# A change to a kernel

A Trainium2 kernel in Tile for eight cores. Each change is traced through the code before it is run; then its result is given, and at the end why.

## The inputs

From the reference program:

~~~python
kernel_name = 'mk_conv_preact_d2_conv_nchw768_ffd36f'
def setup_float32(seed: int = 0):
    np.random.seed(seed)
    _w = jnp.asarray
    def _rec_inputs():
        import jax
        import jax.numpy as jnp
        _gk = jax.random.key(0)
        x = -0.0001538 + 1 * jax.random.normal(jax.random.fold_in(_gk, 1), (8, 768, 32, 32), jnp.float32)
        return x
    x = _rec_inputs()
    def _L0_conv_setup():
        import jax, jax.numpy as jnp
        import numpy as np
        NUM_HEADS = 12
        key = jax.random.key(0)
        k1, k2, k3 = jax.random.split(key, 3)
        B, C, H, W = (8, 768, 32, 32)
        x = jax.random.normal(k1, (B, C, H, W), dtype=jnp.float32)
        W_qkv = jax.random.normal(k2, (3 * C, C), dtype=jnp.float32) * C ** (-0.5)
        W_proj = jax.random.normal(k3, (C, C), dtype=jnp.float32) * C ** (-0.5)
        b_proj = jnp.zeros((C,), dtype=jnp.float32)
        return {'x': x, 'W_qkv': W_qkv, 'W_proj': W_proj, 'b_proj': b_proj}
    _L0_conv_all = _L0_conv_setup()
    _L0_conv_in = {k: v for k, v in _L0_conv_all.items() if k in ('W_qkv', 'W_proj', 'b_proj', )}
    del _L0_conv_all
    def _L1_conv_setup():
        import jax, jax.numpy as jnp
        import numpy as np
        K = 7
        PAD = K // 2
        EPS = 1e-12
        def _offsets():
            offs = []
            offs += [(i, i) for i in range(K)]
            offs += [(i, K // 2) for i in range(K)]
            offs += [(i, K - 1 - i) for i in range(K)]
            offs += [(K // 2, i) for i in range(K)]
            return offs
        key = jax.random.key(0)
        k1, k2, k3 = jax.random.split(key, 3)
        B, C, H, W = (8, 768, 64, 64)
        OUT_C = 768
        feature = jax.random.normal(k1, (B, C, H, W), dtype=jnp.float32)
        conv_w = jax.random.normal(k2, (OUT_C, C + 4 * K), dtype=jnp.float32) * 0.02
        conv_b = jax.random.normal(k3, (OUT_C,), dtype=jnp.float32) * 0.02
        return {'feature': feature, 'conv_w': conv_w, 'conv_b': conv_b}
    _L1_conv_all = _L1_conv_setup()
    _L1_conv_in = {k: v for k, v in _L1_conv_all.items() if k in ('conv_w', 'conv_b', )}
    del _L1_conv_all
    return {
        "x": x,
        "L0_conv_W_qkv": _L0_conv_in["W_qkv"],
        "L0_conv_W_proj": _L0_conv_in["W_proj"],
        "L0_conv_b_proj": _L0_conv_in["b_proj"],
        "L1_conv_conv_w": _L1_conv_in["conv_w"],
        "L1_conv_conv_b": _L1_conv_in["conv_b"],
    }
def setup_inputs():
    return {k: jnp.asarray(v).astype(jnp.bfloat16) for k, v in setup_float32(0).items()}
~~~

## The kernel

This version passes the check below.

~~~python
import numpy as np
from contextlib import ExitStack
from functools import partial as F
from concourse import bass, mybir
from concourse.libnrt import PhysicalAddress, logical_to_physical_core_id, get_dma_mask_from_physical
FP32 = mybir.dt.float32
BF16 = mybir.dt.bfloat16
I32 = mybir.dt.int32
AF = mybir.ActivationFunctionType
ALU = mybir.AluOpType
AX = mybir.AxisListType
POOL = mybir.EngineType.Pool
SP = mybir.EngineType.SP
P = 128
T = 6
N = 1024
HN = 512
STRIDES = (33, 32, 31, 1)
PRI = 20000
def input_shard_spec():
    return {"x": (("core_a", "core_b"), None, None, None)}
def _const_tables():
    blk = np.zeros((P, P), np.float32)
    for g in range(32):
        blk[4 * g:4 * g + 4, 4 * g:4 * g + 4] = 0.25
    offs = [(i, i) for i in range(7)] + [(i, 3) for i in range(7)] + [(i, 6 - i) for i in range(7)] + [(3, i) for i in range(7)]
    mask = np.zeros((N, 28), np.float32)
    for k, (r, c) in enumerate(offs):
        for y in range(32):
            for z in range(32):
                if 0 <= y + r - 3 < 32 and 0 <= z + c - 3 < 32:
                    mask[32 * y + z, k] = 1.0
    return np.concatenate([blk, blk * (2.0 / 3.0)], 1).astype(np.float32), np.ascontiguousarray(mask.reshape(2, 4, P, 28).transpose(0, 2, 1, 3))
def kernel(tc, ins, outs):
    nc = tc.nc
    x_d = ins["x"]
    wq_d = ins["L0_conv_W_qkv"]
    wp_d = ins["L0_conv_W_proj"]
    bp_d = ins["L0_conv_b_proj"]
    wc_d = ins["L1_conv_conv_w"]
    bc_d = ins["L1_conv_conv_b"]
    out = outs[0]
    blk_np, mask_np = _const_tables()
    ident_d = nc.inline_tensor(np.eye(P, dtype=np.float32), name="ident_tab")
    blk_d = nc.inline_tensor(blk_np, name="blk_tab")
    mask_d = nc.inline_tensor(mask_np, name="mask_tab")
    gd = [nc.dram_tensor(f"g_band{ph}", [P, 4, 328], BF16) for ph in range(2)]
    rowd = [nc.dram_tensor(f"a_rows{ph}", [3, 2048], BF16) for ph in range(2)]
    rd = [nc.dram_tensor(f"rn_row{ph}", [1, 776], BF16) for ph in range(2)]
    with ExitStack() as ctx:
        const = ctx.enter_context(tc.sbuf_pool(name="const", bufs=1))
        big = ctx.enter_context(tc.sbuf_pool(name="big", bufs=1))
        wrk = ctx.enter_context(tc.sbuf_pool(name="wrk", bufs=2))
        ear_ctx = ctx.enter_context(ExitStack())
        ear = ear_ctx.enter_context(tc.sbuf_pool(name="ear", bufs=1))
        s_sp = nc.sync.partition_id() % 2
        s_act = nc.scalar.partition_id() % 2
        xts = [ear.tile([P, T, N], BF16, name=f"xt{ph}") for ph in range(2)]
        def load_x(ph, engs):
            xv = x_d[ph].rearrange("(p t) h w -> p t (h w)", t=T)
            for t in range(0, T, 2):
                for half in range(2):
                    eng, s = engs[half]
                    off = s * HN if half == 0 else HN - s * HN
                    eng.dma_start(out=xts[ph][:, t:t + 2, HN * half:HN * half + HN], in_=xv[:, t:t + 2, bass.ds(off, HN)])
        load_x(0, [(nc.sync, s_sp), (nc.scalar, s_act)])
        ident = const.tile([P, P], BF16, name="ident")
        nc.gpsimd.dma_start(out=ident[:], in_=ident_d[:, :])
        blk = const.tile([P, 2, P], FP32, name="blk")
        nc.gpsimd.dma_start(out=blk[:].rearrange("p a b -> p (a b)"), in_=blk_d[:, :])
        wraws = []
        def load_wr(hp):
            for w in range(2):
                wr = ear.tile([P, 768], BF16, name=f"wr{hp}_{w}", tag="wr", bufs=6)
                nc.sync.dma_start(out=wr[:], in_=wq_d[bass.ds(s_sp * 384 + (768 * (1 + w) + 128 * hp), 128), :])
                wraws.append(wr)
        for hp in range(3):
            load_wr(hp)
        wpr = ear.tile([P, T, 768], BF16, name="wpr", tag="wraw")
        wpv = wp_d.rearrange("(p t) c -> p t c", t=T)
        nc.sync.dma_start(out=wpr[:, :, 0:384], in_=wpv[:, :, bass.ds(s_sp * 384, 384)])
        nc.sync.dma_start(out=wpr[:, :, 384:768], in_=wpv[:, :, bass.ds(384 - s_sp * 384, 384)])
        load_x(1, [(nc.sync, s_sp), (nc.sync, s_sp)])
        bpr = const.tile([P, T], FP32, name="bpr")
        nc.gpsimd.dma_start(out=bpr[:], in_=bp_d.rearrange("(p t) -> p t", t=T))
        bcr = const.tile([P, T], FP32, name="bcr")
        nc.gpsimd.dma_start(out=bcr[:], in_=bc_d.rearrange("(p t) -> p t", t=T))
        maskt = const.tile([P, 4, 28], FP32, name="maskt")
        nc.sync.dma_start(out=maskt[:].rearrange("p j k -> p (j k)"),
                          in_=mask_d[bass.ds(s_sp, 1), :, :, :].rearrange("o p j k -> (o p) (j k)"))
        ones = const.tile([P, 8], BF16, name="ones")
        nc.vector.memset(ones[:], 1.0)
        for ph in range(2):
            nc.gpsimd.dma_start(out=rd[ph][0:1, 0:8], in_=ones[0:1, :])
        Or = [ear.tile([P, 3, 4, P], BF16, name=f"Or{ph}") for ph in range(2)]
        hl = [big.tile([P, 2, T, 96], BF16, name=f"hl{ph}") for ph in range(2)]
        ed = [big.tile([P, 2, T, 96], BF16, name=f"ed{ph}") for ph in range(2)]
        str_ = [const.tile([P, 2], FP32, name=f"str{ph}") for ph in range(2)]
        Gb = [big.tile([P, 4, 328], BF16, name=f"Gb{ph}") for ph in range(2)]
        for ph in range(2):
            nc.gpsimd.memset(Gb[ph][:, :, 0:4], 0.0)
            nc.gpsimd.memset(Gb[ph][:, :, 324:328], 0.0)
        psW = ctx.enter_context(tc.psum_pool(name="psW", bufs=2))
        ps_ctx = ctx.enter_context(ExitStack())
        psB = ps_ctx.enter_context(tc.psum_pool(name="psB", bufs=1))
        pro_ctx = ctx.enter_context(ExitStack())
        psA = pro_ctx.enter_context(tc.psum_pool(name="psA", bufs=2))
        px = [psW]
        def rsqrt(v, shape, name):
            y = wrk.tile(shape, FP32, name=f"{name}_y", tag=f"rq_y{shape[1]}")
            h = wrk.tile(shape, I32, name=f"{name}_h", tag=f"rq_h{shape[1]}")
            q = wrk.tile(shape, FP32, name=f"{name}_q", tag=f"rq_q{shape[1]}")
            nc.vector.tensor_scalar(out=h[:], in0=v.bitcast(I32), scalar1=1, scalar2=None, op0=ALU.logical_shift_right)
            nc.vector.tensor_scalar(out=y[:].bitcast(I32), in0=h[:], scalar1=-1.0, scalar2=float(0x5f3759df), op0=ALU.mult, op1=ALU.add)
            for _ in range(3):
                nc.vector.tensor_mul(q[:], y[:], y[:])
                nc.vector.scalar_tensor_tensor(out=q[:], in0=q[:], scalar=-0.5, in1=v, op0=ALU.mult, op1=ALU.mult)
                nc.vector.scalar_tensor_tensor(out=y[:], in0=q[:], scalar=1.5, in1=y[:], op0=ALU.add, op1=ALU.mult)
            return y
        mhalf = const.tile([P, 6], FP32, name="mhalf")
        nc.vector.memset(mhalf[:], -0.5)
        def pow_load():
            warm = wrk.tile([P, 1], FP32, name="warm", tag="warm")
            nc.gpsimd.tensor_tensor(out=warm[:], in0=stats[1, 2][0][:, 0, 0:1], in1=mhalf[:, 0:1], op=ALU.mult)
        def group_affine(st, name, pool_pow=False):
            ps = psW.tile([P, 2], FP32, name=f"{name}_ps", tag="w")
            nc.tensor.matmul(ps[:], lhsT=blk[:, 0, :], rhs=st[:], start=True, stop=True)
            mv = wrk.tile([P, 2], FP32, name=f"{name}_mv", tag="ga0")
            nc.vector.tensor_copy(mv[:], ps[:])
            var = wrk.tile([P, 1], FP32, name=f"{name}_var", tag="ga1")
            nc.vector.tensor_mul(var[:], mv[:, 0:1], mv[:, 0:1])
            nc.vector.tensor_sub(var[:], mv[:, 1:2], var[:])
            nc.vector.tensor_scalar(out=var[:], in0=var[:], scalar1=0.0, scalar2=1e-5, op0=ALU.max, op1=ALU.add)
            if pool_pow:
                rstd = wrk.tile([P, 1], FP32, name=f"{name}_rs", tag="ga5")
                nc.gpsimd.tensor_tensor(out=rstd[:], in0=var[:], in1=mhalf[:, 0:1], op=ALU.pow)
            else:
                rstd = rsqrt(var[:], [P, 1], name)
            nmr = wrk.tile([P, 1], FP32, name=f"{name}_nmr", tag="ga4")
            nc.vector.tensor_scalar(out=nmr[:], in0=mv[:, 0:1], scalar1=rstd[:], scalar2=-1.0, op0=ALU.mult, op1=ALU.mult)
            return rstd, nmr
        epst = const.tile([P, 1], FP32, name="epst")
        nc.vector.memset(epst[:], 1e-5)
        def group_affine_act(terms, name):
            ps = psW.tile([P, 2], FP32, name=f"{name}_ps", tag="w")
            for i, (w, st) in enumerate(terms):
                nc.tensor.matmul(ps[:], lhsT=blk[:, w, :], rhs=st, start=(i == 0), stop=(i == len(terms) - 1))
            mv = wrk.tile([P, 2], FP32, name=f"{name}_mv", tag="ga0")
            nc.vector.tensor_copy(mv[:], ps[:])
            nv = wrk.tile([P, 1], FP32, name=f"{name}_nv", tag="ga1")
            nc.vector.scalar_tensor_tensor(out=nv[:], in0=mv[:, 0:1], scalar=mv[:, 0:1], in1=mv[:, 1:2], op0=ALU.mult, op1=ALU.subtract)
            nc.vector.tensor_scalar(out=nv[:], in0=nv[:], scalar1=0.0, scalar2=None, op0=ALU.min)
            std = wrk.tile([P, 1], FP32, name=f"{name}_sd", tag="ga2")
            nc.scalar.activation(std[:], nv[:], AF.Sqrt, bias=epst[:], scale=-1.0)
            rstd = wrk.tile([P, 1], FP32, name=f"{name}_rstd", tag="ga3")
            nc.vector.reciprocal(rstd[:], std[:])
            nmr = wrk.tile([P, 1], FP32, name=f"{name}_nmr", tag="ga4")
            nc.vector.tensor_scalar(out=nmr[:], in0=mv[:, 0:1], scalar1=rstd[:], scalar2=-1.0, op0=ALU.mult, op1=ALU.mult)
            return rstd, nmr
        lastE = []
        bst1 = [const.tile([P, 12, 6], FP32, name=f"bst1_{ph}") for ph in range(2)]
        xns = {}
        gn1 = {}
        def gn1_stat(ph, t):
            for h in range(2):
                nc.vector.bn_stats(out=bst1[ph][:, 2 * t + h, :], in_=xts[ph][:, t, HN * h:HN * h + HN])
        def mean_e2(bst, name):
            mv = wrk.tile([P, 2], FP32, name=f"{name}_m", tag="me0")
            nc.vector.bn_aggr(out=mv[:], in_=bst)
            st = wrk.tile([P, 2], FP32, name=f"{name}_s", tag="me1")
            nc.vector.tensor_copy(st[:, 0:1], mv[:, 0:1])
            nc.vector.scalar_tensor_tensor(out=st[:, 1:2], in0=mv[:, 0:1], scalar=mv[:, 0:1], in1=mv[:, 1:2], op0=ALU.mult, op1=ALU.add)
            return st
        def gn1_affine(ph):
            gn1[ph] = group_affine(mean_e2(bst1[ph][:], "g1b"), f"gn1_{ph}")
        accs = const.tile([P, 4, 2], FP32, name="accs")
        def gn1_first_stats():
            acts = [(1, 0), (1, 1), (3, 0), (5, 1)]
            k = 0
            for t in range(T):
                for h in range(2):
                    sl = slice(HN * h, HN * h + HN)
                    if (t, h) in acts:
                        i = acts.index((t, h))
                        junk = wrk.tile([P, HN], BF16, name="junk", tag="junk")
                        nc.scalar.activation(junk[:], xts[0][:, t, sl], AF.Identity, scale=1.0 / 6144.0, accum_out=accs[:, i, 0:1])
                        junk = wrk.tile([P, HN], BF16, name="junk", tag="junk")
                        nc.scalar.activation(junk[:], xts[0][:, t, sl], AF.Square, scale=6144.0 ** -0.5, accum_out=accs[:, i, 1:2])
                    else:
                        nc.vector.bn_stats(out=bst1[0][:, k, :], in_=xts[0][:, t, sl])
                        k += 1
        def gn1_first_affine():
            st8 = mean_e2(bst1[0][:, 0:8, :], "g1a")
            gn1[0] = group_affine_act([(0, accs[:, i, :]) for i in range(4)] + [(1, st8[:])], "gn1_0")
        def gn1_apply(ph, half):
            if half == 0:
                xns[ph] = ear.tile([P, T, N], BF16, name=f"xn{ph}", tag="xn")
            rstd, nmr = gn1[ph]
            sl = slice(HN * half, HN * half + HN)
            for t in range(T):
                if ph == 0 and t >= 4:
                    nc.scalar.activation(xns[ph][:, t, sl], xts[ph][:, t, sl], AF.Identity, bias=nmr[:], scale=rstd[:])
                else:
                    nc.vector.tensor_scalar(out=xns[ph][:, t, sl], in0=xts[ph][:, t, sl], scalar1=rstd[:], scalar2=nmr[:], op0=ALU.mult, op1=ALU.add)
        wkv = [ear.tile([P, T, 256], BF16, name=f"wkv{hp}") for hp in range(3)]
        def kv_transpose(hp, w, copy):
            wrv = wraws[2 * hp + w][:].rearrange("p (c t) -> p t c", t=T)
            psf = psA.tile([P, 2 * N], BF16, name="wt_ps", tag="ab")
            ps = psf[:, 0:768].rearrange("p (t o) -> p t o", t=T)
            for t in range(T):
                nc.tensor.transpose(ps[:, t, :], wrv[:, t, :], ident[:])
            copy(wkv[hp][:, :, 128 * w:128 * w + 128], ps)
        wpT = ear.tile([P, 6, T, 128], BF16, name="wpT")
        wcT = big.tile([P, T, T, 128], BF16, name="wcT")
        wkT = big.tile([28, T, 128], BF16, name="wkT")
        def p_transpose(j, copy):
            if j < 3:
                psf = psA.tile([P, 2 * N], BF16, name="wt_ps", tag="ab")
            else:
                psf = psW.tile([P, N], BF16, name="wt_ps", tag="w")
            ps = psf[:, 0:768].rearrange("p (t o) -> p t o", t=T)
            for to in range(T):
                nc.tensor.transpose(ps[:, to, :], wpr[:, to, 128 * j:128 * j + 128], ident[:])
            copy(wpT[:, j, :, :], ps)
        wcr_box = []
        def load_wc():
            wcr = ear.tile([P, T, 796], BF16, name="wcr", tag="wraw")
            w = nc.sync.dma_start(out=wcr[:], in_=wc_d.rearrange("(p t) c -> p t c", t=T))
            tc.add_manual_dep(w.ins, row_reads[0, 1].ins.name, mybir.DependencyInfo(mybir.DependencyClass.Sync, mybir.DependencyReason.DATA), reason="row first")
            wcr_box.append(wcr)
        def c_transpose(to):
            wcr = wcr_box[0]
            wv = wcr[:, to, 0:768].rearrange("p (c t) -> p t c", t=T)
            ps = px[0].tile([P, T, 128], BF16, name="wt_ps", tag="w")
            for t in range(T):
                nc.tensor.transpose(ps[:, t, :], wv[:, t, :], ident[:])
            nc.vector.tensor_copy(wcT[:, to, :, :], ps[:])
        def k_transpose():
            wcr = wcr_box[0]
            ps = psW.tile([28, T, 128], BF16, name="wk_ps", tag="w")
            for to in range(T):
                nc.tensor.transpose(ps[:, to, :], wcr[:, to, 768:796], ident[:])
            nc.vector.tensor_copy(wkT[:], ps[:])
        aT = [ear.tile([P, 6, HN], BF16, name=f"aT{ph}") for ph in range(2)]
        x1 = [big.tile([P, T, HN], BF16, name=f"x1_{ph}") for ph in range(2)]
        x1a = x1[1]
        SC = 0.125 / (63.0 * 63.0)
        bsts, vsbs, stats, abs_, Os = {}, {}, {}, {}, {}
        def qkv_unit(ph, hp, j2):
            if j2 == 0:
                bsts[ph, hp] = wrk.tile([P, 8, 4, 6], FP32, name="bst", tag="bst", bufs=3)
                vsbs[ph, hp] = ear.tile([P, 8, 2, 65], BF16, name="vsb", tag="vsb", bufs=3)
                nc.vector.memset(vsbs[ph, hp][:, :, :, 64:65], 1.0)
            bst = bsts[ph, hp]
            ps = px[0].tile([P, 2, 256], FP32, name="qkv_ps", tag="w")
            for jj in range(2):
                j = 2 * j2 + jj
                for t in range(T):
                    nc.tensor.matmul(ps[:, jj, :], lhsT=xns[ph][:, t, 128 * j:128 * j + 128], rhs=wkv[hp][:, t, :], start=(t == 0), stop=(t == T - 1))
            for jj in range(2):
                j = 2 * j2 + jj
                for q in range(4):
                    nc.vector.bn_stats(out=bst[:, j, q, :], in_=ps[:, jj, 64 * q:64 * q + 64])
            if (ph, hp) == (0, 0):
                nc.scalar.copy(vsbs[ph, hp][:, 2 * j2:2 * j2 + 2, :, 0:64], ps[:, :, 128:256].rearrange("p j (h d) -> p j h d", h=2))
            else:
                nc.vector.tensor_copy(
                    vsbs[ph, hp][:, 2 * j2:2 * j2 + 2, :, 0:64],
                    ps[:, :, 128:256].rearrange("p j (h d) -> p j h d", h=2))
        def var_unit(ph, hp):
            bst = bsts[ph, hp]
            dif = wrk.tile([P, 8, 4], FP32, name="dif", tag="dif")
            nc.vector.tensor_sub(dif[:], bst[:, :, :, 1], bst[:, :, :, 4])
            nc.vector.tensor_mul(dif[:], dif[:], dif[:])
            s2 = wrk.tile([P, 8, 4], FP32, name="s2", tag="s2")
            nc.vector.tensor_add(s2[:], bst[:, :, :, 2], bst[:, :, :, 5])
            m2 = wrk.tile([P, 8, 4], FP32, name="m2", tag="m2", bufs=3)
            nc.vector.scalar_tensor_tensor(out=m2[:], in0=dif[:], scalar=16.0, in1=s2[:], op0=ALU.mult, op1=ALU.add)
            bm = wrk.tile([P, 2], FP32, name="bm", tag="bm")
            nc.vector.reduce_max(bm[:], m2[:, :, 0:2].rearrange("p j h -> p h j"), axis=AX.X)
            bg = wrk.tile([P, 2], FP32, name="bg", tag="bg")
            nc.gpsimd.partition_all_reduce(bg[:], bm[:], P, bass.bass_isa.ReduceOp.max)
            av = wrk.tile([P, 2, 8], BF16, name="av", tag="av", bufs=3)
            nc.vector.tensor_copy(av[:], m2[:, :, 2:4].rearrange("p j h -> p h j"))
            bsc = wrk.tile([P, 2, 8], FP32, name="bsc", tag="bsc", bufs=3)
            for h in range(2):
                nc.vector.tensor_scalar(out=bsc[:, h, :], in0=m2[:, :, h], scalar1=bg[:, h:h + 1], scalar2=SC, op0=ALU.subtract, op1=ALU.mult)
            stats[ph, hp] = (bsc, av)
        def ab_unit(ph, hp, h):
            _, av = stats[ph, hp]
            ab = psA.tile([P, N], FP32, name="ab", tag="ab")
            for j in range(8):
                nc.tensor.matmul(ab[:, 128 * j:128 * j + 128], lhsT=av[:, h, j:j + 1].to_broadcast([P, P]), rhs=ident[:], start=True, stop=True)
            abs_[ph, hp, h] = ab[:]
        row_reads = {}
        def ab_row(ph, hp):
            _, av = stats[ph, hp]
            nc.sync.dma_start(out=bass.AP(rowd[ph], 2048 * hp, [[1, P], [128, 16]]), in_=av[:].rearrange("p h j -> p (h j)"))
            abr = ear.tile([P, 2, N], BF16, name="abr", tag="abr", bufs=2)
            row_reads[ph, hp] = nc.sync.dma_start(out=abr[:].rearrange("p h n -> p (h n)"), in_=bass.AP(rowd[ph], 2048 * hp, [[0, P], [1, 2048]]))
            for h in range(2):
                abs_[ph, hp, h] = abr[:, h, :]
        def own_T(ph, hp):
            ps = psW.tile([P, HN], BF16, name="aT_ps", tag="w")
            for j in range(4):
                nc.tensor.transpose(ps[:, 128 * j:128 * j + 128], Os[ph][:, 0, hp, j, :], ident[:])
            nc.vector.tensor_copy(aT[ph][:, hp, :], ps[:])
        def recv_T(ph, hp):
            ps = psW.tile([P, HN], BF16, name="aT_ps", tag="w")
            for j in range(4):
                nc.tensor.transpose(ps[:, 128 * j:128 * j + 128], Or[ph][:, hp, j, :], ident[:])
            nc.vector.tensor_copy(aT[ph][:, 3 + hp, :], ps[:])
        def spread(bg, left):
            n = -(-len(bg) // left)
            for _ in range(n):
                f = bg.pop(0)
                if getattr(f, "func", None) is ab_unit:
                    with tc.high_priority(offset=PRI):
                        f()
                else:
                    f()
        def attn(ph, hp, bg):
            bsc, _ = stats[ph, hp]
            if hp == 0:
                Os[ph] = ear.tile([P, 2, 3, 4, 128], BF16, name="O", tag="O")
            O = Os[ph]
            for h in range(2):
                ab = abs_[ph, hp, h]
                acc = psB.tile([P, 2, 512], FP32, name="acc")
                for t in range(8):
                    with tc.high_priority(offset=PRI):
                        E = wrk.tile([P, N], BF16, name="E", tag="E", bufs=6)
                        lastE[:] = [E]
                        nc.scalar.activation(E[:], ab, AF.Exp, scale=bsc[:, h, t:t + 1])
                        for j in range(8):
                            c0 = 65 * (j % 4)
                            nc.tensor.matmul(acc[:, j // 4, c0:c0 + 65], lhsT=E[:, 128 * j:128 * j + 128], rhs=vsbs[ph, hp][:, t, h, :],
                                             start=(t == 0 and j % 4 == 0), stop=(t == 7), skip_group_check=True)
                    if bg:
                        spread(bg, 16 - 8 * h - t)
                with tc.high_priority(offset=PRI):
                    accv = acc[:, :, 0:260].rearrange("p b (j d) -> p b j d", d=65)
                    rc = wrk.tile([P, 2, 4, 1], FP32, name="rc", tag="rc")
                    nc.vector.reciprocal(rc[:], accv[:, :, :, 64:65])
                    for b in (1, 0):
                        nc.vector.tensor_mul(O[:, b, hp, :, 64 * h:64 * h + 64], accv[:, b, :, 0:64], rc[:, b].to_broadcast([P, 4, 64]))
        def proj_mm(pool, tag, ph, chunks, to):
            ps = pool.tile([P, HN], FP32, name="pj_ps", tag=tag)
            for i, ch in enumerate(chunks):
                nc.tensor.matmul(ps[:], lhsT=wpT[:, ch, to, :], rhs=aT[ph][:, ch, :], start=(i == 0), stop=(i == len(chunks) - 1))
            return ps
        bst2 = const.tile([P, T, 6], FP32, name="bst2")
        def proj_a(to):
            ps = proj_mm(px[0], "w", 0, range(6), to)
            nc.vector.scalar_tensor_tensor(out=x1[0][:, to, :], in0=ps[:], scalar=bpr[:, to:to + 1], in1=xts[0][:, to, 0:HN], op0=ALU.add, op1=ALU.add)
            nc.vector.bn_stats(out=bst2[:, to, :], in_=x1[0][:, to, :])
        def proj_b1(to):
            ps = proj_mm(px[0], "w", 1, (0, 1, 3, 4), to)
            nc.vector.scalar_tensor_tensor(out=x1a[:, to, :], in0=ps[:], scalar=bpr[:, to:to + 1], in1=xts[1][:, to, 0:HN], op0=ALU.add, op1=ALU.add)
        sum1 = const.tile([P, T], FP32, name="sum1")
        sq1 = const.tile([P, T], FP32, name="sq1")
        def proj_b2(pool, tag, to):
            ps = proj_mm(pool, tag, 1, (2, 5), to)
            nc.vector.scalar_tensor_tensor(out=x1[1][:, to, :], in0=ps[:], scalar=0.0, in1=x1a[:, to, :], op0=ALU.add, op1=ALU.add,
                                           accum_out=sum1[:, to:to + 1])
            junk = wrk.tile([P, HN], BF16, name="junk", tag="junk")
            nc.scalar.activation(junk[:], x1[1][:, to, :], AF.Square, accum_out=sq1[:, to:to + 1])
        fp = [big.tile([P, T, 22, 32], BF16, name=f"fp{ph}") for ph in range(2)]
        st2 = [const.tile([P, 2], FP32, name=f"st2_{ph}") for ph in range(2)]
        corr = [big.tile([28, HN], BF16, name=f"corr{ph}") for ph in range(2)]
        ot = [big.tile([P, T, HN], BF16, name=f"ot{ph}") for ph in range(2)]
        gn2, Ss, Rss, last_reads = {}, {}, {}, {}
        def half_stats(ph):
            if ph == 0:
                st = mean_e2(bst2[:], "g2a")
                nc.vector.tensor_scalar(out=st2[0][:], in0=st[:], scalar1=0.5, scalar2=None, op0=ALU.mult)
            else:
                nc.vector.reduce_sum(st2[1][:, 0:1], sum1[:], axis=AX.X)
                nc.vector.reduce_sum(st2[1][:, 1:2], sq1[:], axis=AX.X)
                nc.vector.tensor_scalar(out=st2[1][:], in0=st2[1][:], scalar1=1.0 / 6144.0, scalar2=None, op0=ALU.mult)
        def gn2_affine(ph):
            if ph == 1:
                gn2[ph] = group_affine_act([(0, st2[ph][:]), (0, str_[ph][:])], "gn2_1")
                return
            st = wrk.tile([P, 2], FP32, name="st2t")
            nc.vector.tensor_add(st[:], st2[ph][:], str_[ph][:])
            gn2[ph] = group_affine(st, f"gn2_{ph}", pool_pow=True)
        def f_apply(ph, t):
            rstd, nmr = gn2[ph]
            nc.vector.tensor_scalar(out=fp[ph][:, t, 3:19, :], in0=x1[ph][:, t, :].rearrange("p (h w) -> p h w", w=32), scalar1=rstd[:], scalar2=nmr[:], op0=ALU.mult, op1=ALU.add)
        def f_halo(ph, side):
            rstd, nmr = gn2[ph]
            r0 = 0 if side == 0 else 19
            nc.vector.tensor_scalar(out=fp[ph][:, :, r0:r0 + 3, :], in0=hl[ph][:, side, :, :].rearrange("p t (h w) -> p t h w", w=32), scalar1=rstd[:], scalar2=nmr[:], op0=ALU.mult, op1=ALU.add)
        def gram(pool, tag, ph, j):
            ps = pool.tile([P, 320], FP32, name="g_ps", tag=tag)
            for t in range(T):
                nc.tensor.matmul(ps[:], lhsT=fp[ph][:, t, 3 + 4 * j:7 + 4 * j, :].rearrange("p h w -> p (h w)"),
                                 rhs=fp[ph][:, t, 4 * j:4 * j + 10, :].rearrange("p h w -> p (h w)"), start=(t == 0), stop=(t == T - 1))
            nc.vector.tensor_copy(Gb[ph][:, j, 4:324], ps[:])
        def skew_write(ph):
            eng = nc.scalar if ph == 1 else nc.sync
            eng.dma_start(out=gd[ph][:, :, :], in_=Gb[ph][:])
        def skew_read(ph):
            eng = nc.scalar if ph == 1 else nc.sync
            S = big.tile([P, 4, 199], BF16, name=f"S{ph}")
            last_reads[ph, 0] = eng.dma_start(out=S[:], in_=bass.AP(gd[ph], 1, [[4 * 328 + 1, P], [328, 4], [1, 199]]))
            Ss[ph] = S
        sqs = {}
        def square(ph, t):
            f2 = fp[ph][:, t, :, :].rearrange("p h w -> p (h w)")
            if ph == 0:
                sq = ear.tile([P, 768], BF16, name="sqf", tag="wr", bufs=T)
                nc.vector.tensor_mul(sq[:, 0:704], f2, f2)
                sqs[ph, t] = sq[:, 0:704]
            else:
                sq = wrk.tile([P, N], BF16, name="sqe", tag="E", bufs=6)
                nc.scalar.activation(sq[:, 0:704], f2, AF.Square)
                sqs[ph, t] = sq[:, 0:704]
        def norms(ph):
            ps = psW.tile([P, 8], FP32, name="n_ps", tag="w")
            for q in range(6):
                m = min(128, 704 - 128 * q)
                for t in range(T):
                    nc.tensor.matmul(ps[0:m, q:q + 1], lhsT=sqs[ph, t][:, 128 * q:128 * q + m], rhs=ones[:, 0:1],
                                     start=(q == 0 and t == 0), stop=(t == T - 1), skip_group_check=True)
            ss = wrk.tile([P, 6], FP32, name="ss", tag="ss")
            nc.vector.memset(ss[:], 1.0)
            nc.vector.tensor_scalar(out=ss[:, 0:5], in0=ps[:, 0:5], scalar1=1e-24, scalar2=None, op0=ALU.max)
            nc.vector.tensor_scalar(out=ss[0:64, 5:6], in0=ps[0:64, 5:6], scalar1=1e-24, scalar2=None, op0=ALU.max)
            rnb = wrk.tile([P, 6], BF16, name="rnb", tag="rnb")
            if ph == 1:
                sd = wrk.tile([P, 6], FP32, name="sd", tag="sd")
                nc.scalar.activation(sd[:], ss[:], AF.Sqrt)
                with nc.allow_low_precision("bf16 norms"):
                    nc.vector.reciprocal(rnb[:], sd[:])
            else:
                nc.gpsimd.tensor_tensor(out=rnb[:], in0=ss[:], in1=mhalf[:], op=ALU.pow)
            eng = nc.scalar if ph == 1 else nc.sync
            eng.dma_start(out=rd[ph][0, 3:771].rearrange("(q p) -> p q", p=P), in_=rnb[:])
            skew_read(ph)
            R = big.tile([P, 4, 199], BF16, name=f"R{ph}")
            last_reads[ph, 1] = eng.dma_start(out=R[:], in_=bass.AP(rd[ph], 0, [[1, P], [128, 4], [1, 199]]))
            M = wrk.tile([P, 4, 28], FP32, name="M", tag="M")
            nc.vector.tensor_mul(M[:], maskt[:], R[:, :, 99:100].to_broadcast([P, 4, 28]))
            Rss[ph] = (R, M)
        def corr_unit(ph):
            S, (R, M) = Ss[ph], Rss[ph]
            C = wrk.tile([P, 4, 28], FP32, name="C", tag="C")
            for fi, st in enumerate(STRIDES):
                s0 = 99 - 3 * st
                sl = slice(s0, s0 + 6 * st + 1, st)
                nc.vector.tensor_mul(C[:, :, 7 * fi:7 * fi + 7], S[:, :, sl], R[:, :, sl])
            Cb = wrk.tile([P, 4, 28], BF16, name="Cb", tag="Cb")
            nc.vector.tensor_mul(Cb[:], C[:], M[:])
            ps = psW.tile([28, HN], BF16, name="ct_ps", tag="w")
            for j in range(4):
                nc.tensor.transpose(ps[:, 128 * j:128 * j + 128], Cb[:, j, :], ident[:])
            nc.vector.tensor_copy(corr[ph][:], ps[:])
        cvs = {}
        def conv_main(pool, tag, ph, to):
            ps = pool.tile([P, HN], FP32, name="cv_ps", tag=tag)
            for t in range(T):
                nc.tensor.matmul(ps[:], lhsT=wcT[:, to, t, :], rhs=fp[ph][:, t, 3:19, :].rearrange("p h w -> p (h w)"), start=(t == 0), stop=False)
            cvs[ph, to] = ps
        def conv_end(ph, to):
            ps = cvs[ph, to]
            nc.tensor.matmul(ps[:], lhsT=wkT[:, to, :], rhs=corr[ph][:], start=False, stop=True)
            nc.vector.scalar_tensor_tensor(out=ot[ph][:, to, :], in0=ps[:], scalar=bcr[:, to:to + 1], in1=x1[ph][:, to, :], op0=ALU.add, op1=ALU.add)
        def conv_a(to, pool=None, tag="w"):
            pool = pool or px[0]
            conv_main(pool, tag, 0, to)
            conv_end(0, to)
        def arm_info(arm):
            rank = arm.logical % 8
            base = arm.logical - rank
            return rank, [logical_to_physical_core_id(base + r, arm.node_id_4) for r in range(8)]
        ov = out.rearrange("b (p t) h w -> p t b (h w)", t=T)
        rbd = [nc.dram_tensor(f"gather{c}", [7, P, 2, HN], BF16) for c in range(3)]
        def gather_a(cc, c, sem):
            ts = slice(2 * c, 2 * c + 2)
            eng = nc.sync if c == 0 else nc.scalar
            for arm in tc.SwitchCoreId([POOL, SP] if c == 0 else [POOL, SP, mybir.EngineType.Activation], n=128):
                rank, phys = arm_info(arm)
                root = phys[0]
                if rank == 0:
                    cc.wait_entry_barrier(synchronizes=[rbd[c][:, :, :, :]])
                    tot = sum(bin(get_dma_mask_from_physical(phys[r], root)).count("1") for r in range(1, 8))
                    eng.dma_start(out=ov[:, ts, 0, 0:HN], in_=ot[0][:, ts, :])
                    cc.wait_inc(cc.sems[sem], tot, acquire=[rbd[c][:, :, :, :]])
                    for t in range(2):
                        rv = rbd[c][:, :, t, :].rearrange("r p n -> p r n")
                        eng.dma_start(out=ov[:, 2 * c + t, 0:8:2, HN:2 * HN], in_=rv[:, 0:7:2, :])
                        eng.dma_start(out=ov[:, 2 * c + t, 2:8:2, 0:HN], in_=rv[:, 1:7:2, :])
                else:
                    pa = PhysicalAddress.from_phys(root)
                    mask = get_dma_mask_from_physical(arm.pa.phys, root)
                    cc.remote_dma(rbd[c][rank - 1], ot[0][:, ts, :], remote_sem=cc.sems[sem], pid=pa.pnc, routing_id=pa.rid, dma_engine_mask=mask)
        with tc.collective(replica_groups=[list(range(8))], alternate_barrier_sems=True, sems=8,
                           shared_outs=[t[:] for t in Or + hl + str_] + [rbd[0][:, :, :, :]]) as cc:
            def send_pair(moves):
                for arm in tc.SwitchCoreId([POOL], n=128):
                    rank, phys = arm_info(arm)
                    peer = phys[rank ^ 1]
                    pa = PhysicalAddress.from_phys(peer)
                    mask = get_dma_mask_from_physical(arm.pa.phys, peer)
                    for dst, src, k in moves:
                        cc.remote_dma(dst, src, remote_sem=cc.sems[k], pid=pa.pnc, routing_id=pa.rid, dma_engine_mask=mask)
            def send_O(ph, h0, h1, k):
                send_pair([(Or[ph][:, h0:h1], Os[ph][:, 1, h0:h1], k)])
                cc.wait_inc(cc.sems[k], 16, acquire=[Or[ph][:, h0:h1]], expected_ns=1200)
            def send_edges(ph):
                half_stats(ph)
                nc.vector.tensor_copy(ed[ph][:, 0], x1[ph][:, :, HN - 96:HN])
                nc.vector.tensor_copy(ed[ph][:, 1], x1[ph][:, :, 0:96])
                send_pair([(str_[ph][:], st2[ph][:], 5 + ph), (hl[ph][:], ed[ph][:], 3 + ph)])
                cc.wait_inc(cc.sems[5 + ph], 16, acquire=[str_[ph][:]], expected_ns=1000)
                cc.wait_inc(cc.sems[3 + ph], 16, acquire=[hl[ph][:]], expected_ns=1000)
            with tc.manual_schedule(engines={mybir.EngineType.PE, mybir.EngineType.Activation, mybir.EngineType.DVE}):
                warm = wrk.tile([P, 1], FP32, name="warm", tag="warm")
                nc.scalar.activation(warm[:], epst[:], AF.Sqrt)
                gn1_first_stats()
                for w in range(2):
                    kv_transpose(0, w, nc.scalar.copy)
                gn1_first_affine()
                gn1_apply(0, 0)
                gn1_apply(0, 1)
                kv_transpose(1, 0, nc.scalar.copy)
                warm = wrk.tile([P, 1], FP32, name="warm", tag="warm")
                nc.scalar.activation(warm[:], gn1[0][0][:], AF.Exp, scale=0.0)
                qkv_unit(0, 0, 0)
                kv_transpose(1, 1, nc.scalar.copy)
                qkv_unit(0, 0, 1)
                kv_transpose(2, 0, nc.scalar.copy)
                kv_transpose(2, 1, nc.scalar.copy)
                qkv_unit(0, 0, 2)
                p_transpose(0, nc.scalar.copy)
                p_transpose(1, nc.scalar.copy)
                qkv_unit(0, 0, 3)
                p_transpose(2, nc.scalar.copy)
                var_unit(0, 0)
                qkv_unit(0, 1, 0)
                qkv_unit(0, 1, 1)
                ab_unit(0, 0, 0)
                ab_unit(0, 0, 1)
            def kv(ph, hp, js=range(4)):
                return [F(qkv_unit, ph, hp, j2) for j2 in js]
            def ready(ph, hp):
                return [F(var_unit, ph, hp), F(ab_row, ph, hp)]
            nop = lambda: None
            S1 = [F(gn1_stat, 1, t) for t in range(T)]
            attn(0, 0, kv(0, 1, (2, 3)) + ready(0, 1) + S1 + [F(gn1_affine, 1)] + [F(p_transpose, j, nc.vector.tensor_copy) for j in range(3, 6)])
            pro_ctx.close()
            px[0] = ps_ctx.enter_context(tc.psum_pool(name="psX", bufs=4, reuse_waits="tile"))
            attn(0, 1, kv(0, 2) + ready(0, 2) + [load_wc] + [F(gn1_apply, 1, 0), F(gn1_apply, 1, 1), F(own_T, 0, 0)] + kv(1, 0) + ready(1, 0))
            attn(0, 2, [F(own_T, 0, 1)] + [F(c_transpose, to) for to in range(T)] + [k_transpose]
                 + kv(1, 1) + ready(1, 1))
            attn(1, 0, [F(own_T, 0, 2), F(send_O, 0, 0, 3, 0)] + kv(1, 2)
                 + [F(recv_T, 0, 0), F(recv_T, 0, 1), F(recv_T, 0, 2)] + ready(1, 2) + [pow_load] + [F(proj_a, to) for to in range(2)])
            attn(1, 1, [F(proj_a, 2), F(own_T, 1, 0)] + [F(proj_a, to) for to in range(3, 6)] + [F(send_edges, 0), F(gn2_affine, 0)]
                 + [F(f_apply, 0, t) for t in range(3)] + [F(f_halo, 0, 0), F(f_halo, 0, 1)] + [F(f_apply, 0, t) for t in range(3, 6)]
                 + [F(square, 0, t) for t in range(T)] + [F(gram, px[0], "w", 0, j) for j in range(4)] + [F(skew_write, 0), F(norms, 0)])
            attn(1, 2, [F(send_O, 1, 0, 2, 1), F(own_T, 1, 1), F(recv_T, 1, 0), F(recv_T, 1, 1)]
                 + [F(proj_b1, to) for to in range(T)] + [F(corr_unit, 0), F(conv_a, 0), F(conv_a, 1)])
            with tc.high_priority(offset=PRI):
                send_O(1, 2, 3, 2)
                own_T(1, 2)
                warm = wrk.tile([P, 1], FP32, name="warm", tag="warm")
                nc.scalar.activation(warm[:], lastE[0][:, 0:1], AF.Sqrt)
            gather_a(cc, 0, 7)
            ps_ctx.close()
            psC = ctx.enter_context(tc.psum_pool(name="psC", bufs=6, reuse_waits="tile"))
            ENG = {mybir.EngineType.PE, mybir.EngineType.Activation, mybir.EngineType.DVE}
            with tc.manual_schedule(engines=ENG):
                conv_main(psC, "c", 0, 2)
                conv_main(psC, "c", 0, 3)
                recv_T(1, 2)
                for to in range(T):
                    proj_b2(psC, "c", to)
                send_edges(1)
        ear_ctx.close()
        late = ctx.enter_context(tc.sbuf_pool(name="late", bufs=1, reuse_waits="tile"))
        CH = (3, 2, 1)
        rb = [late.tile([P, 7, n, HN], BF16, name=f"rb{c}") for c, n in enumerate(CH)]
        with tc.collective(replica_groups=[list(range(8))], alternate_barrier_sems=True, sems=8,
                           shared_outs=[r[:] for r in rb] + [r[:, :, :, :] for r in rbd[1:]]) as cc:
            def gather_b():
                for arm in tc.SwitchCoreId([POOL, SP, mybir.EngineType.Activation], n=128):
                    rank, phys = arm_info(arm)
                    root = phys[0]
                    if rank == 0:
                        cc.wait_entry_barrier(synchronizes=[r[:] for r in rb])
                        masks = [get_dma_mask_from_physical(phys[r], root) for r in range(1, 8)]
                        for far in range(2):
                            eng = nc.scalar if far else nc.sync
                            rows = range(3, 7) if far else range(0, 3)
                            tot = sum(bin(masks[i]).count("1") for i in rows)
                            t0 = 0
                            for c, n in enumerate(CH):
                                ts = slice(t0, t0 + n)
                                t0 += n
                                if not far:
                                    eng.dma_start(out=ov[:, ts, 1, 0:HN], in_=ot[1][:, ts, :])
                                cc.wait_inc(cc.sems[2 + 3 * far + c], tot, acquire=[rb[c][:, rows.start:rows.stop]])
                                for i in rows:
                                    r = i + 1
                                    eng.dma_start(out=ov[:, ts, 2 * (r // 2) + 1, HN * (r % 2):HN * (r % 2) + HN], in_=rb[c][:, i])
                    else:
                        pa = PhysicalAddress.from_phys(root)
                        mask = get_dma_mask_from_physical(arm.pa.phys, root)
                        t0 = 0
                        for c, n in enumerate(CH):
                            cc.remote_dma(rb[c][:, rank - 1], ot[1][:, t0:t0 + n, :], remote_sem=cc.sems[2 + 3 * (rank >= 4) + c], pid=pa.pnc, routing_id=pa.rid, dma_engine_mask=mask)
                            t0 += n
            with tc.manual_schedule(engines=ENG):
                conv_main(psW, "w", 0, 4)
                conv_end(0, 2)
                conv_end(0, 3)
                gather_a(cc, 1, 0)
                gn2_affine(1)
                conv_main(psW, "w", 0, 5)
                for t in range(T):
                    f_apply(1, t)
                    if t == 2:
                        f_halo(1, 0)
                        f_halo(1, 1)
                conv_end(0, 4)
                conv_end(0, 5)
                for t in range(T):
                    square(1, t)
                for j in range(4):
                    gram(psC, "c", 1, j)
                skew_write(1)
                norms(1)
                gather_a(cc, 2, 1)
                for to in range(T):
                    conv_main(psC, "c", 1, to)
                corr_unit(1)
                for to in range(T):
                    conv_end(1, to)
            gather_b()
~~~

## The check

Each version is built for the chip and then run in the instruction-level simulator with its race detector on. The run must end, and the outputs must be finite and agree with the reference within bounds. A version can fail by a data race, a semaphore race, a deadlock, NaN or inf, wrong values, a read of memory that it has not written, or a refusal by the build. The simulator fills memory that was never written with NaN and refuses most reads of bytes that still belong to an earlier tile. Tile gives a tile its slot at its first write; tiles of one tag take their slots in the order in which the code first writes them, while other ready work may be reordered; a deadlock over slots is found when the kernel is built. The race detector takes semaphore waits and drains, with what follows from them, as order. Queue order serves between TensorE's matmuls and transposes, except in the row-tile case below; on another engine it does not order a compute instruction's write after an earlier compute instruction's read, whatever the distance. It also counts as data races, when nothing orders them, two engines on one PSUM bank and 32-partition quadrant, reads included; two matmuls from different row tiles of one tiling mode into one bank and quadrant; and two Pool instructions in which different Q7 cores both read or both write the same 16 partitions, the cores being counted from each operand's start partition. A wait on an engine's compute instruction covers its earlier compute instructions. Most reads of SBUF or PSUM bytes last written under another tensor's name are refused, padding included.

## Change 1, to the kernel above

~~~diff
--- before.py
+++ after.py
@@ -226,7 +226,7 @@
         def load_wc():
             wcr = ear.tile([P, T, 796], BF16, name="wcr", tag="wraw")
             w = nc.sync.dma_start(out=wcr[:], in_=wc_d.rearrange("(p t) c -> p t c", t=T))
-            tc.add_manual_dep(w.ins, row_reads[0, 1].ins.name, mybir.DependencyInfo(mybir.DependencyClass.Sync, mybir.DependencyReason.DATA), reason="row first")
+            tc.add_manual_dep(w.ins, row_reads[0, 2].ins.name, mybir.DependencyInfo(mybir.DependencyClass.Sync, mybir.DependencyReason.DATA), reason="row first")
             wcr_box.append(wcr)
         def c_transpose(to):
             wcr = wcr_box[0]
@@ -549,10 +549,10 @@
                 return [F(var_unit, ph, hp), F(ab_row, ph, hp)]
             nop = lambda: None
             S1 = [F(gn1_stat, 1, t) for t in range(T)]
-            attn(0, 0, kv(0, 1, (2, 3)) + ready(0, 1) + S1 + [F(gn1_affine, 1)] + [F(p_transpose, j, nc.vector.tensor_copy) for j in range(3, 6)])
+            attn(0, 0, kv(0, 1, (2, 3)) + ready(0, 1) + S1[0:3] + kv(0, 2, (0, 1)) + S1[3:6] + [F(gn1_affine, 1)])
             pro_ctx.close()
             px[0] = ps_ctx.enter_context(tc.psum_pool(name="psX", bufs=4, reuse_waits="tile"))
-            attn(0, 1, kv(0, 2) + ready(0, 2) + [load_wc] + [F(gn1_apply, 1, 0), F(gn1_apply, 1, 1), F(own_T, 0, 0)] + kv(1, 0) + ready(1, 0))
+            attn(0, 1, kv(0, 2, (2, 3)) + ready(0, 2) + [F(p_transpose, j, nc.vector.tensor_copy) for j in range(3, 6)] + [load_wc] + [F(gn1_apply, 1, 0), F(gn1_apply, 1, 1), F(own_T, 0, 0)] + kv(1, 0) + ready(1, 0))
             attn(0, 2, [F(own_T, 0, 1)] + [F(c_transpose, to) for to in range(T)] + [k_transpose]
                  + kv(1, 1) + ready(1, 1))
             attn(1, 0, [F(own_T, 0, 2), F(send_O, 0, 0, 3, 0)] + kv(1, 2)
@@ -561,19 +561,18 @@
                  + [F(f_apply, 0, t) for t in range(3)] + [F(f_halo, 0, 0), F(f_halo, 0, 1)] + [F(f_apply, 0, t) for t in range(3, 6)]
                  + [F(square, 0, t) for t in range(T)] + [F(gram, px[0], "w", 0, j) for j in range(4)] + [F(skew_write, 0), F(norms, 0)])
             attn(1, 2, [F(send_O, 1, 0, 2, 1), F(own_T, 1, 1), F(recv_T, 1, 0), F(recv_T, 1, 1)]
-                 + [F(proj_b1, to) for to in range(T)] + [F(corr_unit, 0), F(conv_a, 0), F(conv_a, 1)])
+                 + [F(proj_b1, to) for to in range(T)] + [F(corr_unit, 0), F(conv_a, 0)])
             with tc.high_priority(offset=PRI):
                 send_O(1, 2, 3, 2)
                 own_T(1, 2)
                 warm = wrk.tile([P, 1], FP32, name="warm", tag="warm")
                 nc.scalar.activation(warm[:], lastE[0][:, 0:1], AF.Sqrt)
-            gather_a(cc, 0, 7)
             ps_ctx.close()
             psC = ctx.enter_context(tc.psum_pool(name="psC", bufs=6, reuse_waits="tile"))
             ENG = {mybir.EngineType.PE, mybir.EngineType.Activation, mybir.EngineType.DVE}
             with tc.manual_schedule(engines=ENG):
-                conv_main(psC, "c", 0, 2)
-                conv_main(psC, "c", 0, 3)
+                conv_a(1, psC, "c")
+                gather_a(cc, 0, 7)
                 recv_T(1, 2)
                 for to in range(T):
                     proj_b2(psC, "c", to)
@@ -613,25 +612,25 @@
                             cc.remote_dma(rb[c][:, rank - 1], ot[1][:, t0:t0 + n, :], remote_sem=cc.sems[2 + 3 * (rank >= 4) + c], pid=pa.pnc, routing_id=pa.rid, dma_engine_mask=mask)
                             t0 += n
             with tc.manual_schedule(engines=ENG):
+                conv_a(2, psC, "c")
+                conv_main(psC, "c", 0, 3)
+                gn2_affine(1)
                 conv_main(psW, "w", 0, 4)
-                conv_end(0, 2)
-                conv_end(0, 3)
-                gather_a(cc, 1, 0)
-                gn2_affine(1)
-                conv_main(psW, "w", 0, 5)
                 for t in range(T):
                     f_apply(1, t)
                     if t == 2:
                         f_halo(1, 0)
                         f_halo(1, 1)
-                conv_end(0, 4)
-                conv_end(0, 5)
+                conv_end(0, 3)
                 for t in range(T):
                     square(1, t)
                 for j in range(4):
                     gram(psC, "c", 1, j)
                 skew_write(1)
                 norms(1)
+                gather_a(cc, 1, 0)
+                conv_end(0, 4)
+                conv_a(5, psW)
                 gather_a(cc, 2, 1)
                 for to in range(T):
                     conv_main(psC, "c", 1, to)
~~~

### Trace

1. The diff, in order.
 - `load_wc`: the manual edge names `row_reads[0, 2]` instead of `[0, 1]`. It concerns the load of `wcr`, tag "wraw".
 - `attn(0, 0)`: `qkv_unit(0,2,0)` and `(0,2,1)` move in and `p_transpose` 3 to 5 move out. Touched: psW tag "w", `bst`, `vsb`.
 - `attn(0, 1)`: only `j2` 2 and 3 of `kv(0, 2)` remain, and `p_transpose` 3 to 5 now stand before `load_wc`.
 - `attn(1, 2)`: `conv_a(1)` leaves.
 - `gather_a(cc, 0, 7)` moves behind `ps_ctx.close()` into the manual block, after `conv_a(1, psC, "c")`. The `conv_main` calls of 2 and 3 leave that block.
 - Second collective: convolutions 2 to 5 are reordered over psC and psW, and `gather_a(cc, 1, 0)` moves behind `norms(1)`.

2. Does the key `(0, 2)` exist when `load_wc` runs? The `attn(0, 1)` list is qkv(2), qkv(3), var, `ab_row(0,2)`, p3, p4, p5, `load_wc`, two applies, own_T, four qkv, var, ab_row, which is 17 items. At left=16, n=ceil(17/16)=2; then 15 items meet 15 turns, one each. `ab_row(0,2)` is item 4 and `load_wc` item 8, so the key is set and its instruction is earlier. The edge again points at an earlier row read, so it closes no cycle.

3. Does `wcr` overwrite `wpr` while it is being read? Both use "wraw" in a bufs=1 pool. The last reader of `wpr` is `p_transpose(5)`, item 7, one ahead of `load_wc`. The slot release depends on all accessors, so the load waits for those transposes. They need only `wpr`, `ident` and a psW slot, none of which depends on a later SP transfer.

4. `wpT[:, 3..5]` is written in `attn(0, 1)`. Its first reader is `proj_a(0)` in `attn(1, 0)`, so the writer precedes it under the same name. A j≥3 transpose takes psW `[P, N]` BF16, 2048 bytes, one bank. psW is not closed by `pro_ctx.close()`, and the `psA` branch is only for j<3.

5. Early `kv(0, 2, (0, 1))`. The list of `attn(0, 0)` now has 2+2+3+2+3+1 = 13 items over 16 turns, one each, leaving nothing over. `j2 == 0` creates the third `bst` and third `vsb`; both have bufs=3, held by (0,0), (0,1), (0,2). The fourth, (1,0), comes in `attn(0, 1)`, when `attn(0, 0)` no longer reads `vsb` (0,0) and `var_unit(0,0)` has read its `bst`. `wkv[2]` was filled in the opening block. `px[0]` is psW at call time; later units 2 and 3 draw from psX, and each unit has its own tile. Only `bst` and `vsb` carry over, and those live in SBUF.

6. Does `gn1_apply(1, 0)` take the single "xn" slot before `kv(0, 2)` has read it? Units (0,2,2) and (0,2,3) are items 1 and 2; the apply is item 9. The slot waits for those readers. `gn1_affine(1)` still follows all six `gn1_stat` calls and precedes the apply.

7. `abr` has two buffers: (0,1), (0,2), then (1,0). The third write belongs to the last item, called at h=1, t=7, after the last Exp reading (0,1) has been traced. The release has an existing reader and no circular wait.

8. `conv_a(1, psC, "c")`. `corr_unit(0)` and `conv_a(0)` remain items 11 and 12 of the 12 in `attn(1, 2)`. The moved call reads `fp[0]`, `wcT`, `wkT`, `corr[0]`, all earlier. Its psC tile may lie on banks of psB or psX; the pool waits for those tiles, whose readers (DVE multiplies, copies) do not depend on it. psC with 6 banks plus psW with 2 is 8. `ot[0][:, 0:2]` is complete before `gather_a(0)`.

9. Can the moved gather deadlock the cores? On rank 0, POOL or SP may sit in the wait on semaphore 7 ahead of `send_edges(1)`. The increments come from ranks 1 to 7, whose gather is likewise ahead of their `send_edges(1)` and needs only ph 0 data. Rank 1 needs no ph 1 edge from rank 0 to send it, so no cycle arises. Semaphore 7 is not used elsewhere there: O uses 0, 1, 2 and edges use 3 to 6.

10. First psC tiles: cv1, then six pj tiles, seven over six slots. The seventh waits for cv1 or a pj read by DVE, whose instructions stand earlier in manual order. In the second collective cv2 ends at once. cv3 is held through applies and ends before `square`, so the four grams find room. Then six `conv_main(1, to)` hold six slots; cv2, cv3 and the grams all have earlier readers.

11. gn2_ps is read into `mv` before n_ps starts. Could cv5 then stall? n_ps is read by the `ss` instructions in `norms(1)`, and cv4 by `conv_end(0, 4)`, both ahead of `conv_a(5, psW)`. ct_ps comes after both are evacuated. Interleaved groups use separate banks: cv4 stays open in its own bank while norms and grams run in others, so no `first_mm` clears its bits, which the Trainium skill (PSUM page) ties to the bank and quadrants written.

12. Late gathers. `gather_a(1)` sends `ot[0][:, 2:4]`: `conv_a(2)` and `conv_end(0, 3)` are earlier. `gather_a(2)` sends 4:6: `conv_end(0, 4)` and `conv_a(5)` are earlier. Outputs 0 to 5 are each computed once. On rank 0 ACT enters the gather after Sqrt and the S and R reads have been issued, so `corr_unit(1)` is not starved. Other ranks' sends depend on ph 1 edges, exchanged in the first collective, so the wait ends. Semaphores 0 and 1 stay apart from `gather_b`'s 2 to 7.

13. Does anything in the second collective still read `ear` memory under `rb`? Convolutions read `big` tiles, `square(1)` uses `wrk`, and the moved calls use `ot`, `x1`, `bcr`. None is in `ear`.

14. Forecast: no fault is found. The riskiest new access is the `wcr` load over `wpr` with the transposes moved; it is closed by the slot release, which depends on all accessors of `wpr` and so waits for those transposes. Next is cv4 held across `norms(1)`, closed by psW's second slot being free once `mv` is copied. A pass is expected.

Verdict before the run: it passes the check (chance of passing: 90 in 100).

### Result

The version passed the check.

## Why change 1 passed

A near version deadlocked:

~~~text
concourse.bass_interp.DeadlockException: Deadlock detected!
Tile n_ps_3797 (needed by I-3798, InstMatmult from kernel.py::425) is waiting for a slot of tag 'w' of pool 'psW' (bufs=2); all of that tag's slots are held by cv_ps_3728, cv_ps_3735.
If the tiles on a line above must be live at the same time, raise bufs= for their tag or give some of them another tag.
Core 0, ins I-3799, InstMatmult from kernel.py::425 deadlocked waiting for instruction I-3798, InstMatmult from kernel.py::425 to start in instruction I-3799
Core 0, ins I-3800, InstMatmult from kernel.py::425 deadlocked waiting for instruction I-3799, InstMatmult from kernel.py::425 to start in instruction I-3800
[cut]
~~~

From that version to this one:

~~~diff
--- before.py
+++ after.py
@@ -617,5 +617,4 @@
                 gn2_affine(1)
                 conv_main(psW, "w", 0, 4)
-                conv_main(psW, "w", 0, 5)
                 for t in range(T):
                     f_apply(1, t)
@@ -632,5 +631,5 @@
                 gather_a(cc, 1, 0)
                 conv_end(0, 4)
-                conv_end(0, 5)
+                conv_a(5, psW)
                 gather_a(cc, 2, 1)
                 for to in range(T):
~~~

The tightest place is pool `psW`, tag "w", `bufs=2`, in the second collective's `manual_schedule` block, where PE, Activation and DVE keep the written order. `conv_main(psW, "w", 0, 4)` opens a tile that stays live until `conv_end(0, 4)`, and `norms(1)` between them needs its own "w" tile, `n_ps`. In the passing version `gn2_affine(1)` has already copied its PSUM tile into `mv`, and convolution 5 is only `conv_a(5, psW)` after `conv_end(0, 4)`. So `n_ps` finds the second slot free.

The near version wrote `conv_main(psW, "w", 0, 5)` before `norms(1)` and `conv_end(0, 5)` after it. Both slots were then held by unfinished convolution tiles. The message says so: `n_ps_3797` waits for a slot of tag 'w' of pool 'psW' (bufs=2), "held by cv_ps_3728, cv_ps_3735". Their releases need the two `conv_end` calls, whose matmuls and DVE reads stand behind `norms(1)` in the fixed order. The deciding rule, slots per tag released only after their last accessor, comes from the code and the message. Tile finds this while building, so no program would reach a chip.

The trace in hindsight. The forecast was right. Step 11 decided it: it follows "w" through cv4, `n_ps` and cv5 and shows that one slot is free at `norms(1)`. One false statement is in step 9: "Semaphore 7 is not used elsewhere there" holds, but "POOL or SP may sit in the wait on semaphore 7" is false for POOL: `cc.wait_inc` with its defaults executes nothing and holds no engine; later accesses of the `acquire=` buffer wait, here rank 0's reads of `rbd[0]`. Those reads are issued with `nc.sync`, so SP can wait for the count there, and POOL does not. The absence of a cycle stands. The pass settles the doubts over the moved gathers, the "wraw" reuse and the psC reuse in the simulator.

To carry over. When a split accumulation is moved in a manually ordered block, count the slots of its PSUM tag held open at every other tile of that tag between its `conv_main` and its `conv_end`.
